# Attention-weight DRAM round trip split in two, and the last groups' expert-list scatters queued and paced through the early expert blocks

A Trainium2 kernel in Tile, reviewed for correctness before it was run.

## The reference

~~~python
import numpy as np
import jax
import jax.numpy as jnp
def _softmax(x, axis=-1):
    return jax.nn.softmax(x, axis=axis)
def _gelu(x):
    return jax.nn.gelu(x, approximate=True)
def _silu(x):
    return jax.nn.silu(x)
def _sigmoid(x):
    return jax.nn.sigmoid(x)
def _layernorm(x, axis=-1, eps=1e-05):
    m = jnp.mean(x, axis=axis, keepdims=True)
    v = jnp.var(x, axis=axis, keepdims=True)
    return (x - m) / jnp.sqrt(v + eps)
def _scatter_add(tgt, idx, src, axis=0):
    return tgt.at[idx].add(src)
def _segment_sum(src, seg, n):
    return jax.ops.segment_sum(src, seg, n)
kernel_name = 'mk_xattn_ffn_d1_seqx_r4_61b588'
def setup_inputs(seed: int=0):
    np.random.seed(seed)
    _w = jnp.asarray
    def _rec_inputs():
        import jax
        import jax.numpy as jnp
        _rk = jax.random.key(seed)
        x = 0.0002279 + 0.9999 * jax.random.normal(jax.random.fold_in(_rk, 1), (4, 1024, 256), jnp.float32)
        _lenS = 1024 - jax.random.randint(jax.random.fold_in(_rk, 7), (4,), 0, max(1, 1024 // 4) + 1, jnp.int32)
        _lenS2 = 77 - jax.random.randint(jax.random.fold_in(_rk, 8), (4,), 0, max(1, 77 // 4) + 1, jnp.int32)
        _ctx_1024P = jax.random.normal(jax.random.fold_in(_rk, 11), (4, 16, 256), jnp.float32)
        _ctx_1024c = jax.random.dirichlet(jax.random.fold_in(_rk, 511), 0.3 * jnp.ones((16,), jnp.float32), (4, 77))
        _ctx_1024t = jnp.einsum('bsk,bkd->bsd', _ctx_1024c, _ctx_1024P)
        _ctx_1024t = _ctx_1024t * jax.lax.rsqrt(jnp.mean(jnp.square(_ctx_1024t)) + 1e-12) * 0.953939
        ctx_1024 = -0.000392918 + 0.999932 * (_ctx_1024t + 0.3 * jax.random.normal(jax.random.fold_in(_rk, 611), (4, 77, 256), jnp.float32))
        fside_Bx16_0 = 0.119436 + 0.907674 * jax.random.normal(jax.random.fold_in(_rk, 12), (4, 16), jnp.float32)
        return (x, ctx_1024, fside_Bx16_0)
    x, ctx_1024, fside_Bx16_0 = _rec_inputs()
    def _L0_xattn_setup():
        import jax, jax.numpy as jnp
        import numpy as np
        DIM = 256
        HEADS = 16
        DIM_HEAD = 64
        INNER = HEADS * DIM_HEAD
        EPS = 1e-05
        def layernorm(x, w, b):
            mu = jnp.mean(x, axis=-1, keepdims=True)
            var = jnp.mean(jnp.square(x - mu), axis=-1, keepdims=True)
            return (x - mu) * jax.lax.rsqrt(var + EPS) * w + b
        key = jax.random.key(seed)
        ks = jax.random.split(key, 9)
        b, n1, n2 = (4, 1024, 64)
        x = jax.random.normal(ks[0], (b, n1, DIM), dtype=jnp.float32)
        latents = jax.random.normal(ks[1], (b, n2, DIM), dtype=jnp.float32)
        shift = jax.random.normal(ks[2], (b, HEADS), dtype=jnp.float32)
        scale = jax.random.normal(ks[3], (b, HEADS), dtype=jnp.float32)
        s = 1.0 / np.sqrt(DIM)
        Wq = jax.random.normal(ks[4], (DIM, INNER), dtype=jnp.float32) * s
        Wkv = jax.random.normal(ks[5], (DIM, 2 * INNER), dtype=jnp.float32) * s
        Wout = jax.random.normal(ks[6], (INNER, DIM), dtype=jnp.float32) * (1.0 / np.sqrt(INNER))
        ln1_w = jnp.ones((DIM,), jnp.float32)
        ln1_b = jnp.zeros((DIM,), jnp.float32)
        ln2_w = jnp.ones((DIM,), jnp.float32)
        ln2_b = jnp.zeros((DIM,), jnp.float32)
        return {'x': x, 'latents': latents, 'shift': shift, 'scale': scale, 'ln1_w': ln1_w, 'ln1_b': ln1_b, 'ln2_w': ln2_w, 'ln2_b': ln2_b, 'Wq': Wq, 'Wkv': Wkv, 'Wout': Wout}
    _L0_xattn_all = _L0_xattn_setup()
    _L0_xattn_in = {k: v for k, v in _L0_xattn_all.items() if k in ('ln1_w', 'ln1_b', 'ln2_w', 'ln2_b', 'Wq', 'Wkv', 'Wout')}
    del _L0_xattn_all
    def _L0_ffn_setup():
        import jax, jax.numpy as jnp
        import numpy as np
        NUM_EXPERTS_TOTAL = 9
        TOP_K = 2
        key = jax.random.key(seed)
        k0, k1, k2, k3, k4 = jax.random.split(key, 5)
        B, S, H, I = (2, 512, 256, 704)
        E = NUM_EXPERTS_TOTAL
        x = jax.random.normal(k0, (B, S, H), dtype=jnp.float32)
        Wr = jax.random.normal(k1, (H, E), dtype=jnp.float32) * 0.02
        Wg = jax.random.normal(k2, (E, H, I), dtype=jnp.float32) * 0.02
        Wu = jax.random.normal(k3, (E, H, I), dtype=jnp.float32) * 0.02
        Wd = jax.random.normal(k4, (E, I, H), dtype=jnp.float32) * 0.02
        return {'x': x, 'Wr': Wr, 'Wg': Wg, 'Wu': Wu, 'Wd': Wd}
    _L0_ffn_all = _L0_ffn_setup()
    _L0_ffn_in = {k: v for k, v in _L0_ffn_all.items() if k in ('Wr', 'Wg', 'Wu', 'Wd')}
    del _L0_ffn_all
    return {'x': x, 'ctx_1024': ctx_1024, 'fside_Bx16_0': fside_Bx16_0, 'L0_xattn_ln1_w': _L0_xattn_in['ln1_w'], 'L0_xattn_ln1_b': _L0_xattn_in['ln1_b'], 'L0_xattn_ln2_w': _L0_xattn_in['ln2_w'], 'L0_xattn_ln2_b': _L0_xattn_in['ln2_b'], 'L0_xattn_Wq': _L0_xattn_in['Wq'], 'L0_xattn_Wkv': _L0_xattn_in['Wkv'], 'L0_xattn_Wout': _L0_xattn_in['Wout'], 'L0_ffn_Wr': _L0_ffn_in['Wr'], 'L0_ffn_Wg': _L0_ffn_in['Wg'], 'L0_ffn_Wu': _L0_ffn_in['Wu'], 'L0_ffn_Wd': _L0_ffn_in['Wd']}
def reference(x, ctx_1024, fside_Bx16_0, L0_xattn_ln1_w, L0_xattn_ln1_b, L0_xattn_ln2_w, L0_xattn_ln2_b, L0_xattn_Wq, L0_xattn_Wkv, L0_xattn_Wout, L0_ffn_Wr, L0_ffn_Wg, L0_ffn_Wu, L0_ffn_Wd):
    import jax
    import jax.numpy as jnp
    def _L0_xattn_ref(x, latents, shift, scale, ln1_w, ln1_b, ln2_w, ln2_b, Wq, Wkv, Wout):
        import jax, jax.numpy as jnp
        import numpy as np
        DIM = 256
        HEADS = 16
        DIM_HEAD = 64
        INNER = HEADS * DIM_HEAD
        EPS = 1e-05
        def layernorm(x, w, b):
            mu = jnp.mean(x, axis=-1, keepdims=True)
            var = jnp.mean(jnp.square(x - mu), axis=-1, keepdims=True)
            return (x - mu) * jax.lax.rsqrt(var + EPS) * w + b
        b = x.shape[0]
        xn = layernorm(x, ln1_w, ln1_b)
        ln = layernorm(latents, ln2_w, ln2_b)
        q = ln @ Wq
        kv = xn @ Wkv
        k, v = jnp.split(kv, 2, axis=-1)
        q = q.reshape(b, -1, HEADS, DIM_HEAD)
        k = k.reshape(b, -1, HEADS, DIM_HEAD)
        v = v.reshape(b, -1, HEADS, DIM_HEAD)
        q = q * (1.0 + scale[:, None, :, None]) + shift[:, None, :, None]
        attn_scale = DIM_HEAD ** (-0.5)
        qk = jnp.einsum('bihd,bjhd->bhij', q.astype(jnp.float32), k.astype(jnp.float32)) * attn_scale
        attn = jax.nn.softmax(qk, axis=-1).astype(v.dtype)
        out = jnp.einsum('bhij,bjhd->bihd', attn, v)
        out = out.reshape(b, -1, INNER)
        return out @ Wout
    def _L0_ffn_ref(x, Wr, Wg, Wu, Wd):
        import jax, jax.numpy as jnp
        import numpy as np
        NUM_EXPERTS_TOTAL = 9
        TOP_K = 2
        B, S, H = x.shape
        E = NUM_EXPERTS_TOTAL
        T = B * S
        logits = jnp.einsum('bsh,he->bse', x, Wr)
        probs = jax.nn.softmax(logits, axis=-1)
        topk_w, topk_idx = jax.lax.top_k(probs, TOP_K)
        topk_w = topk_w / jnp.sum(topk_w, axis=-1, keepdims=True)
        xf = x.reshape(T, H)
        wf = topk_w.reshape(T, TOP_K)
        idxf = topk_idx.reshape(T, TOP_K)
        cw = jnp.zeros((T, E), dtype=x.dtype).at[jnp.arange(T)[:, None], idxf].add(wf)
        gate = jax.nn.silu(jnp.einsum('th,ehi->tei', xf, Wg))
        hidden = gate * jnp.einsum('th,ehi->tei', xf, Wu)
        out = jnp.einsum('tei,eih,te->th', hidden, Wd, cw)
        return out.reshape(B, S, H)
    x = x + _L0_xattn_ref(ctx_1024, _layernorm(x, axis=-1), fside_Bx16_0, fside_Bx16_0, L0_xattn_ln1_w, L0_xattn_ln1_b, L0_xattn_ln2_w, L0_xattn_ln2_b, L0_xattn_Wq, L0_xattn_Wkv, L0_xattn_Wout)
    x = x + _L0_ffn_ref(_layernorm(x, axis=-1), L0_ffn_Wr, L0_ffn_Wg, L0_ffn_Wu, L0_ffn_Wd)
    return x
_drawn_inputs = setup_inputs
def setup_inputs(seed=0):
    import zlib
    import numpy as np
    out = dict(_drawn_inputs(seed))
    spreads = {'L0_xattn_ln1_w': (1.0, 0.2),
     'L0_xattn_ln1_b': (0.0, 0.1),
     'L0_xattn_ln2_w': (1.0, 0.2),
     'L0_xattn_ln2_b': (0.0, 0.282)}
    factors = {'L0_ffn_Wr': 3.867, 'L0_ffn_Wg': 3.44, 'L0_ffn_Wu': 3.399, 'L0_ffn_Wd': 3.408}
    for name, (base, spread) in spreads.items():
        noise = np.random.default_rng([zlib.crc32(name.encode()), seed]).standard_normal(out[name].shape)
        drawn = base * np.exp(spread * noise) if base else spread * noise
        out[name] = jnp.asarray(drawn.astype(out[name].dtype))
    for name, factor in factors.items():
        out[name] = (out[name] * factor).astype(out[name].dtype)
    return out
~~~

## The kernel before

This version passed the check below.

Parts that the change does not touch are left out, as marked.

~~~python
from contextlib import ExitStack
import concourse.bass as bass
import concourse.tile as tile
from concourse import mybir
from concourse.masks import make_identity
from concourse._compat import with_exitstack
F32 = mybir.dt.float32
I32 = mybir.dt.int32
U32 = mybir.dt.uint32
AF = mybir.ActivationFunctionType
ALU = mybir.AluOpType
AX = mybir.AxisListType
P = 128
EPS = 1e-5
NOWHERE = 1 << 20
@with_exitstack
def kernel_body(
    ctx: ExitStack,
    tc: tile.TileContext,
    x: bass.AP,
    ctx_in: bass.AP,
    fside: bass.AP,
# ... lines 23 to 34 left out
):
    nc = tc.nc
    B, N, D = x.shape
    J = ctx_in.shape[1]
    H = fside.shape[1]
    INNER = wq.shape[1]
    DH = INNER // H
    E, _, FF = wg.shape
    C = D // P
    NP = H // 2
    TOK = B * N
    TB = 512
    NS = TB // P
    NG = TOK // TB
    GPB = N // TB
    NF = FF // P
    FT = FF - NF * P
    HJ = H * J
    JA = 64
    JR = J - JA
    NR = 2
    HR = H // NR
    KC = NP + NR
    W = 16
    N2 = NP // 2
    NA = KC * P
    DE = D + E
    HB = TB // J
# ... lines 63 to 66 left out
    ATT_SCALE = DH**-0.5
    U = P // 2
    HMAX = (2 * TOK + E * (U - 1)) // U
    NPAIR = -((3 * E - 2 * TOK // U) // 4)
    FLEX = (E + 1) // 2
    NONE = (HMAX - 4 * NPAIR) // 2 - FLEX
    RARE = 1
    LP = TOK + 3 * P
    ROWS = E * LP + (NONE + 1) * P
    assert ROWS % P == 0 and LP % 2 == 0
    G_EARLY = NG - 4
    EARLY = 6
# ... lines 79 to 83 left out
    const = ctx.enter_context(tc.tile_pool(name="const", bufs=1))
    dram = ctx.enter_context(tc.tile_pool(name="dram", bufs=1, space=bass.MemoryType.DRAM))
    y_d = dram.tile([TOK, D], F32, name="y_d")
    u_d = dram.tile([P, NP * DE], F32, name="u_d")
    a_d = [dram.tile([P, NA], F32, name=f"a_d{i}") for i in range(2)]
    list_d = dram.tile([ROWS, 2], I32, name="list_d")
    ident = const.tile([P, P], F32, name="ident")
    make_identity(nc, ident)
    eps_t = const.tile([P, 1], F32, name="eps_t")
    nc.vector.memset(eps_t, EPS)
    ones = const.tile([P, P], F32, name="ones")
    nc.vector.memset(ones, 1.0)
    seen = const.tile([P, E], F32, name="seen")
    nc.vector.memset(seen, 0.0)
    tab = ctx.enter_context(tc.tile_pool(name="tab", bufs=1))
    ps_mm = ctx.enter_context(tc.tile_pool(name="ps_mm", bufs=5, space=bass.MemoryType.PSUM))
    ps_sc = ctx.enter_context(tc.tile_pool(name="ps_sc", bufs=1, space=bass.MemoryType.PSUM))
    assert len(banks) == 3
    stat = ctx.enter_context(tc.tile_pool(name="stat", bufs=4))
# ... lines 103 to 105 left out
    BH = B // 2
    def mm_tile(name):
        return ps_mm.tile([P, TB], F32, tag="mm", name=name)
    turn_of = [0]
    def bank_tile(name):
# ... lines 111 to 114 left out
        return ps_sc.tile([P, TB], F32, tag=f"sc{k}", name=name)
# ... lines 116 to 121 left out
    for i in (1, 0):
        apool = halves[i].enter_context(tc.tile_pool(name=f"apool{i}", bufs=1))
        g_half[i] = apool.tile([P, BH, C, HJ + E], F32, name=f"g{i}")
        u_half[i] = apool.tile([P, BH, KC, DE], F32, name=f"u{i}")
    g_sb = [g_half[b // BH][:, b % BH] for b in range(B)]
    u_sb = [u_half[b // BH][:, b % BH] for b in range(B)]
    WARM = 8
# ... lines 129 to 136 left out
    rank = const.tile([P, NS, E], F32, name="rank")
    base = const.tile([P, NS, E], F32, name="base")
# ... lines 139 to 141 left out
    def moments(src, n, name):
        k = src.shape[1]
        st = stat.tile([P, k, 6], F32, tag="bn", name=f"bn_{name}")
        mv = stat.tile([P, k, 2], F32, tag="mv", name=f"mv_{name}")
# ... lines 146 to 152 left out
    def open_attention():
        for name, bufs in (("xpool", 4), ("qpool", 2), ("rpool", 2)):
            pools[name] = attention.enter_context(tc.tile_pool(name=name, bufs=bufs, side="right"))
        q = pools["qpool"]
        zs.extend(q.tile([P, D], F32, name=f"z{i}", bufs=1) for i in range(2))
        an_of.append(q.tile([P, NA], F32, name="an", bufs=1))
# ... lines 159 to 163 left out
    def load_x(g):
        xg[g] = pools["xpool"].tile([P, NS, D], F32, tag="x", name=f"x{g}")
        nc.sync.dma_start(out=xg[g], in_=x_v[g])
    zscale, zstats = {}, {}
    def query_stats(g, s):
        if g not in zstats:
            zstats[g] = stat.tile([P, NS, 6], F32, tag="bnq", name=f"bn_q{g}", bufs=2)
        return nc.vector.bn_stats(zstats[g][:, s, :], xg[g][:, s, :])
    def query_variance(g):
        st = zstats.pop(g)
        mv = stat.tile([P, NS, 2], F32, tag="mvq", name=f"mv_q{g}", bufs=3)
        for s in range(NS):
            nc.vector.bn_aggr(mv[:, s, :], st[:, s, :])
        var = stat.tile([P, NS], F32, tag="qvar", name=f"qvar{g}")
        nc.vector.tensor_scalar(var, mv[:, :, 1], 1.0 + EPS, EPS * EPS, ALU.mult, ALU.add)
        zscale[g] = [mv, var]
    def query_root(g):
        sd = stat.tile([P, NS], F32, tag="qsd", name=f"qsd{g}")
        nc.scalar.activation(sd, zscale[g][1], AF.Sqrt)
        zscale[g].append(sd)
    def off_mean(name, g, mv, r):
        o = stat.tile([P, NS], F32, tag=name, name=f"{name}{g}")
        nc.vector.scalar_tensor_tensor(o, mv[:, :, 0], -1.0, r, ALU.mult, ALU.mult)
        return o
    def query_scale(g):
        mv, _, sd = zscale[g]
        r = stat.tile([P, NS], F32, tag="qr", name=f"qr{g}")
# ... lines 191 to 200 left out
    def query_turn(i):
# ... lines 202 to 205 left out
        zT = zTs[i] = pools["qpool"].tile([P, C, P], F32, tag="zT", name=f"zT{i}")
        nc.scalar.copy(zT.rearrange("p c t -> p (c t)"), pz[:, : C * P])
    def scores(i, k):
        zT = zTs[i]
        h, n = banks[k]
        if k == 0:
            nmx[i] = stat.tile([P, H], F32, tag="mx", name=f"mx{i}")
        psc = pscs[k] = ps_sc.tile([P, TB], F32, tag=f"sc{k}", name=f"psc{i}_{k}")
# ... lines 214 to 223 left out
    def exponentials(i, k):
        h, n = banks[k]
        if k == 0:
            exs[i] = pools["qpool"].tile([P, H, J], F32, tag="ex", name=f"ex{i}")
            sms[i] = stat.tile([P, H], F32, tag="sm", name=f"sm{i}")
# ... lines 229 to 233 left out
    def queries_logits(i):
        g, s = divmod(i, NS)
        if s == 0:
            lgs[g] = pools["rpool"].tile([P, NS, E], F32, tag="lg", name=f"lg{g}")
# ... lines 238 to 242 left out
    def attention_weights(i):
        ex, sm = exs.pop(i), sms.pop(i)
        rs = stat.tile([P, H], F32, tag="rs", name=f"rs{i}")
        nc.vector.reciprocal(rs, sm)
# ... lines 247 to 256 left out
            ALU.mult,
        )
    Q = 32
    NQ = P // Q
    def weights_turn(i):
        turned = pools["qpool"].tile([P, NQ, Q, KC], F32, tag="anT", name=f"anT{i}", bufs=1)
        nc.vector.transpose(
            turned.rearrange("p q t k -> p q k t"), an_of[0].rearrange("p (k q t) -> p q k t", q=NQ, t=Q)
        )
        aT = aTs[i] = pools["qpool"].tile([P, NQ, Q * KC], F32, tag="aT", name=f"aT{i}")
        there = a_d[i % 2]
        nc.sync.dma_start(out=there, in_=turned.rearrange("p q t k -> p (q t k)"))
        by_key = there.rearrange("(a i) (q m) -> q i a m", i=Q, q=NQ)
        for q in range(NQ):
            nc.sync.dma_start(out=aT[q * Q : (q + 1) * Q], in_=by_key[q])
    pos = {}
    def values(i):
        b = i // NS // GPB
        aT = aTs.pop(i).rearrange("p a (t k) -> p (a t) k", k=KC)
        po = pos[i] = mm_tile(f"po{i}")
        for n in range(KC):
# ... lines 278 to 280 left out
    def attended(i):
        g, s = divmod(i, NS)
        po = pos.pop(i)
        nc.vector.tensor_tensor(xg[g][:, s, :], po[:, :D], xg[g][:, s, :], ALU.add)
        nc.vector.tensor_tensor(lgs[g][:, s, :], po[:, D:DE], lgs[g][:, s, :], ALU.add)
    def residual_stats(i):
        g, s = divmod(i, NS)
        if s == 0:
            fstats[g] = stat.tile([P, NS, 6], F32, tag="bnf", name=f"bn_f{g}", bufs=2)
        nc.vector.bn_stats(fstats[g][:, s, :], xg[g][:, s, :])
    vsides = ExitStack()
    vside = vsides.enter_context(tc.tile_pool(name="vside", bufs=1))
    with ExitStack() as kvs:
        kside = kvs.enter_context(tc.tile_pool(name="kside", bufs=1))
        crows = kside.tile([2, D], F32, name="crows")
        frows = kside.tile([2, B, NP], F32, name="frows")
# ... lines 297 to 299 left out
        junk = const.tile([P, 1], F32, name="junk")
        nc.scalar.activation(junk, eps_t, AF.Sqrt)
        wrow = kside.tile([P, D], F32, name="wrow")
        wq_sb = kside.tile([P, C, INNER], F32, name="wq_sb")
        wk_sb = kside.tile([P, C, INNER], F32, name="wk_sb")
        QT = 4
        brow = vside.tile([P, NP // QT, B * J], F32, name="brow")
        wv_sb = vside.tile([P, C, INNER], F32, name="wv_sb")
        wo_sb = vside.tile([P, NP, DE], F32, name="wo_sb")
        cx = kside.tile([P, B, D], F32, name="cx")
        wq_v = wq.rearrange("(c p) n -> p c n", p=P)
        quarter = INNER // 4
        for i in range(2):
            at = slice(i * BH, (i + 1) * BH)
            nc.sync.dma_start(out=cx[:J, at], in_=ctx_in[at].rearrange("b j d -> j b d"))
        nc.sync.dma_start(out=wk_sb, in_=wkv[:, :INNER].rearrange("(c p) n -> p c n", p=P))
        nc.sync.dma_start(out=wq_sb, in_=wq_v)
        nc.sync.dma_start(out=wv_sb, in_=wkv[:, INNER:].rearrange("(c p) n -> p c n", p=P))
        nc.sync.dma_start(out=wo_sb[:, :, :D], in_=wout.rearrange("(n p) d -> p n d", p=P))
        qb = kside.tile([P, C, P // QT], F32, name="qb")
        nc.gpsimd.memset(qb, 0.0)
        nc.gpsimd.dma_start(out=qb[:, :, 0], in_=ln2_b.rearrange("(c p) -> p c", p=P))
        wr_sb = vside.tile([P, C, E], F32, name="wr_sb")
        wr_last = vside.tile([P, E], F32, name="wr_last")
        nc.gpsimd.dma_start(out=wr_sb, in_=wr.rearrange("(c p) e -> p c e", p=P))
        nc.gpsimd.dma_start(out=wr_last, in_=wr[D - 1 : D, :].to_broadcast([P, E]))
        fill = kside.tile([P, ROWS * 2 // P], I32, name="fill")
        nc.gpsimd.memset(fill, NOWHERE)
        nc.gpsimd.dma_start(out=list_d.rearrange("(p n) t -> p (n t)", p=P), in_=fill)
        cst = kside.tile([P, B, 6], F32, name="cst")
        cmv = kside.tile([P, B, 2], F32, name="cmv")
# ... lines 331 to 334 left out
        csd = kside.tile([P, B], F32, name="csd")
        cr = kside.tile([P, B], F32, name="cr")
        cm = kside.tile([P, B], F32, name="cm")
        nc.scalar.activation(csd[:J], cmv[:J, :, 1], AF.Sqrt, bias=eps_t[:J])
        wqT = kside.tile([P, NP, D], F32, name="wqT")
        cT = vside.tile([P, C, B * J], F32, name="cT")
        cwb = kside.tile([P, C, 2], F32, name="cwb")
# ... lines 342 to 347 left out
        two = kside.tile([2, 2, P // 2], F32, name="two")
# ... lines 349 to 358 left out
        wlast = kside.tile([P, NP], F32, name="wlast")
# ... lines 360 to 375 left out
        cn = kside.tile([P, B, D], F32, name="cn")
# ... lines 377 to 407 left out
        shift = kside.tile([P, NP, B], F32, name="shift")
        scale1 = kside.tile([P, NP, B], F32, name="scale1")
# ... lines 410 to 417 left out
        cfold_all = kside.tile([P, NP, P // QT], F32, name="cfold")
# ... lines 419 to 423 left out
        TURN = NP - NP // 2
        kT = kside.tile([P, NP, B * J], F32, name="kT")
        kTs = kside.tile([P, NP, B * J], F32, name="kTs")
# ... lines 427 to 445 left out
        crow = kside.tile([P, D], F32, name="crow")
        cq = kside.tile([P, NP], F32, name="cq")
# ... lines 448 to 475 left out
        wz = vside.tile([P, C, E], F32, name="wz")
        WC = 32
        wc_all = vside.tile([P, C, WC], F32, name="wc")
        nc.vector.memset(wc_all, 0.0)
        wc = wc_all[:, :, :E]
        mean = vside.tile([P, E], F32, name="mean")
# ... lines 482 to 494 left out
        vals = vside.tile([P, NP, B, JA], F32, name="vals")
        vrem = vside.tile([P, NP, B, W], F32, name="vrem")
        urem = vside.tile([P, NP, DE], F32, name="urem")
        first = nc.gpsimd.memset(vrem, 0.0)
        tc.add_manual_dep(
# ... lines 500 to 503 left out
        before = const.tile([P, P], F32, name="before")
# ... lines 505 to 508 left out
        tok_i = const.tile([P, NS], I32, name="tok_i")
        nc.gpsimd.iota(tok_i, pattern=[[1, NS]], base=0, channel_multiplier=NS)
        def wide_iota(name, pattern, shape):
            i = kside.tile(shape, I32, name=f"{name}_i")
            nc.gpsimd.iota(i, pattern=pattern, base=0, channel_multiplier=0)
            return i, tab.tile(shape, F32, name=name)
        NU = TOK // U
        steps_i, steps = wide_iota("steps", [[0, E], [U, NU]], [P, E, NU])
        num_i, num = wide_iota("num", [[1, NPAIR], [0, E]], [P, NPAIR, E])
        lane_i = tab.tile([P, 1], I32, name="lane_i")
        nc.gpsimd.iota(lane_i, pattern=[[0, 1]], base=0, channel_multiplier=1)
        lane, lower, upper, lane_half, *nowhere = (
            tab.tile([P, 1], F32, name=n)
# ... lines 522 to 531 left out
        PAD = 8
        sums = {}
        for name in ("early", "pair", "one", "flex"):
            sums[name] = [tab.tile([P, PAD + E], F32, name=f"{name}_sum{k}") for k in range(5)]
# ... lines 536 to 581 left out
        wopool = kvs.enter_context(tc.tile_pool(name="wopool", bufs=1))
        woT = wopool.tile([P, C, INNER], F32, name="woT")
        wl = wopool.tile([2 * WC, TB], F32, name="wl")
# ... lines 585 to 622 left out
        def quarters_of(n, name, left, new):
            pus = [new(f"{name}_{t}") for t in range(2)]
            for k in range(2):
                for t, pu in enumerate(pus):
# ... lines 627 to 630 left out
                    )
            return pus
        def first_keys(b, n, new):
            pus = quarters_of(n, f"pu{b}_{n}", lambda m: vals[:, m, b, :], new)
# ... lines 635 to 642 left out
        def other_keys_there():
            nc.sync.dma_start(out=u_d, in_=urem.rearrange("p n d -> p (n d)"))
        def other_keys_placed(b):
            rows = u_d.rearrange("(k b w) (n m) -> k b (w n) m", b=B, w=W, n=N2)
            for k in range(2):
                nc.sync.dma_start(
                    out=u_sb[b][64 * k : 64 * k + 64, NP:, :],
                    in_=rows[k, b].rearrange("p (t d) -> p t d", t=2),
# ... lines 651 to 661 left out
        QB = TB // P
# ... lines 663 to 688 left out
        queries_logits(0)
        fill((0, 1))
        for n in range(N2):
            other_keys(n)
        other_keys_there()
        for b in range(B):
            other_keys_placed(b)
        attention_weights(0)
        weights_turn(0)
        fill((0, 2), (0, 3))
    left = {(i, k): [(i, k)] if k else [(i, 3), (i, 0)] for i in range(1, B) for k in range(3)}
    sent = []
    def after(i, others, reason):
        for other in others:
            tc.add_manual_dep(
                i.ins, other.ins.name,
                mybir.DependencyInfo(mybir.DependencyClass.Sync, mybir.DependencyReason.DATA),
                reason=reason,
            )
    PRODUCT = "product"
    wide = [P, NS, E]
    routed = {}
    def small(g, name, shape=(P, NS), dt=F32):
        return pools["rpool"].tile(list(shape), dt, tag=f"r_{name}", name=f"r_{name}{g}")
    def over(t):
        return t.unsqueeze(2).to_broadcast(wide)
    def residual(g):
        nc.sync.dma_start(out=out_v[g], in_=xg[g])
        mv = stat.tile([P, NS, 2], F32, tag="mvf", name=f"mv_f{g}", bufs=2)
        st = fstats.pop(g)
        for s in range(NS):
            yield nc.vector.bn_aggr(mv[:, s, :], st[:, s, :])
# ... lines 721 to 724 left out
    def logits(g):
        v = nc.vector
        r = routed[g]["r"] = small(g, "r")
        yield v.reciprocal(r, routed[g]["sd"])
        lg = lgs.pop(g)
        yield v.tensor_tensor(lg, lg, over(r), ALU.mult)
        mx, pb = small(g, "mx"), small(g, "pb", wide)
# ... lines 732 to 736 left out
    def normalised(g):
        y = pools["rpool"].tile([P, NS, D], F32, tag="y", name=f"y{g}", bufs=1)
        r = routed[g]["r"]
        o = off_mean("fo", g, routed[g]["mv"], r)
        for s in range(NS):
# ... lines 742 to 744 left out
            )
        nc.sync.dma_start(out=y_d.rearrange("(g p s) d -> g p s d", p=P, s=NS)[g], in_=y)
    def choices(g):
        v = nc.vector
# ... lines 749 to 772 left out
        yield v.tensor_tensor(seen, cums[:, NS - 1, :], sel[:, NS - 1, :], ALU.add)
        tg = small(g, "tg", (P, NS), I32)
        nc.gpsimd.tensor_scalar(tg, tok_i, g * TB, None, ALU.add)
        entries = []
        for k in range(2):
            entry = small(g, f"entry{k}", (P, NS, 2))
            entries.append(entry)
            nc.gpsimd.tensor_copy(entry.bitcast(I32)[:, :, 0], tg)
            yield v.tensor_tensor(entry[:, :, 1], m[k], rb, ALU.mult)
        routed[g].update(o=o, sel=sel, cums=cums, entries=entries)
    def ranks(g):
        pp = routed[g]["pp"] = mm_tile(f"pp{g}")
        sel, cums = routed[g]["sel"], routed[g]["cums"]
        nc.tensor.matmul(
            pp[:, : NS * E], before, sel.rearrange("p s e -> p (s e)"), start=True, stop=False
        )
        nc.tensor.matmul(
            pp[:, : NS * E], ones, cums.rearrange("p s e -> p (s e)"), start=False, stop=True
        )
    def places(g):
        v = nc.vector
        o, pp, entries = (routed[g][k] for k in ("o", "pp", "entries"))
        at = small(g, "at", wide)
        yield v.tensor_tensor(
            at, pp[:, : NS * E].rearrange("p (s e) -> p s e", s=NS), base, ALU.add
        )
        for k in range(2):
            yield v.tensor_tensor(o[k], o[k], at, ALU.mult)
            place, place_i = small(g, f"pl{k}"), small(g, f"pli{k}", (P, NS), I32)
            yield v.tensor_reduce(place, o[k], AX.X, ALU.add)
            yield v.tensor_copy(place_i, place)
            for s in range(NS):
                i = nc.gpsimd.indirect_dma_start(
                    out=list_d[:, :],
                    out_offset=bass.IndirectOffsetOnAxis(ap=place_i[:, s : s + 1], axis=0),
                    in_=entries[k].bitcast(I32)[:, s, :], in_offset=None,
                    bounds_check=E * LP - 1, oob_is_err=False,
                )
                for other in sent:
                    tc.declare_no_dep(i.ins, other.ins, reason="other places of the lists")
                sent.append(i)
    def row(name):
        return tab.tile([P, E], F32, name=name)
    def count_of(name):
        yield PRODUCT
        pc = mm_tile(f"pc_{name}")
        nc.tensor.matmul(pc[:, :E], ones, seen, start=True, stop=True)
        count = tabs[f"{name}_count"] = row(f"{name}_count")
        yield nc.vector.tensor_copy(count, pc[:, :E])
    tabs = {}
    def place(name, src, n, step, size, shift=None, halves=False):
# ... lines 824 to 833 left out
        past = tab.tile([P, n, E], F32, name=f"{name}_past")
# ... lines 835 to 837 left out
        ef = tab.tile([P, n], F32, name=f"{name}_ef")
        yield v.tensor_reduce(ef, past, AX.X, ALU.add)
        ei = tab.tile([P, n], I32, name=f"{name}_ei")
        yield v.tensor_scalar(ef, ef, float(E - 1), None, ALU.min)
        yield v.tensor_copy(ei, ef)
        weight = row(f"{name}_weight")
        if shift is None:
            yield v.tensor_scalar(weight, src, -float(step), float(size), ALU.mult, ALU.add)
        else:
# ... lines 847 to 851 left out
        at = tab.tile([P, n], F32, name=f"{name}_at")
        yield v.tensor_reduce(at, past, AX.X, ALU.add)
        yield v.scalar_tensor_tensor(at, num[:, :n, 0], float(step), at, ALU.mult, ALU.add)
        if shift is None:
            yield v.tensor_scalar(at, at, lane[:, 0:1], None, ALU.add)
        else:
            first = tab.tile([P, 1], F32, name=f"{name}_first")
# ... lines 859 to 862 left out
        if halves:
            two = at.rearrange("p (m h) -> p m h", h=2)
            n //= 2
            at = tab.tile([P, n], F32, name=f"{name}_both")
            yield v.tensor_scalar(at, two[:, :, 1], upper, None, ALU.mult)
            yield v.scalar_tensor_tensor(at, two[:, :, 0], lower, at, ALU.mult, ALU.add)
        ai = tab.tile([P, n], I32, name=f"{name}_ai")
# ... lines 870 to 878 left out
    def early_blocks():
# ... lines 880 to 883 left out
        begun = tab.tile(list(ends.shape), F32, name="early_begun")
# ... lines 885 to 887 left out
        yield v.tensor_reduce(full, begun, AX.X, ALU.add)
        yield from place("early", full, EARLY, P, LP // 2)
        yield from within("early", full, EARLY, taken)
    def late_blocks():
        v = nc.vector
# ... lines 893 to 914 left out
        total = tab.tile([P, 1], I32, name="flex_total")
        yield v.tensor_copy(total, tabs["flex_ends"][:, E - 1 : E])
        tabs["flex_total"] = total
    LEAD = 2
    NB_W, NB_Y = LEAD + 2, LEAD + 1
    TS = 2 * P
    FA = 4 * P
    FB = FF - FA
    LAST_PAIRS = NPAIR - EARLY - (NONE + FLEX - RARE)
    blocks = [(2, i, "early") for i in range(EARLY)]
    made = {"one": 0, "flex": 0}
    for i in range(NPAIR - EARLY):
        blocks.append((2, i, "pair"))
        if i < NPAIR - EARLY - LAST_PAIRS:
            kind = "flex" if i % 3 == 1 and made["flex"] < FLEX - RARE else "one"
            blocks.append((1, made[kind], kind))
            made[kind] += 1
    assert made == {"one": NONE, "flex": FLEX - RARE} and RARE == 1 and LAST_PAIRS > 3
    NBLK = len(blocks)
    blocks.append((1, FLEX - RARE, "flex"))
    lists = {1: list_d[:, :], 2: list_d.rearrange("(r h) t -> r (h t)", h=2)}
    wgus, downs, xTs, cos = {}, {}, {}, {}
    hids, wds, yins, ids = [], [], [], []
    late = {}
    def of(tiles, j):
        return tiles[j % len(tiles)] if j < NBLK else late[id(tiles)]
    def open_late():
        attention.close()
        pool = ctx.enter_context(tc.tile_pool(name="late", bufs=1, side="right"))
# ... lines 944 to 949 left out
        ):
            late[key] = pool.tile(shape, F32, name=name)
        for t in (late["d2"], late[id(wds)]):
            nc.gpsimd.memset(t[0:64, NF, :], 0.0)
        for key in (id(yins), "co"):
            nc.gpsimd.memset(late[key], 0.0)
    def open_experts():
        for name, bufs in (("wpool", LEAD + 1), ("fpool", 1), ("spool", 2)):
            pools[name] = ctx.enter_context(tc.tile_pool(name=name, bufs=bufs))
        f = pools["fpool"]
        hids.extend(f.tile([P, NF + 1, TS], F32, name=f"hid{i}") for i in range(2))
        wds.extend(f.tile([P, NF + 1, D], F32, name=f"wd{i}") for i in range(NB_W))
        yins.extend(f.tile([P, 2, D], F32, name=f"yin{i}") for i in range(NB_Y))
        ids.extend(f.tile([P, b[0], 2], I32, name=f"ids{j}") for j, b in enumerate(blocks))
        for t in hids + wds:
            nc.gpsimd.memset(t[0:64, NF, :], 0.0)
        for t in yins:
            nc.gpsimd.memset(t, 0.0)
    partly = []
    def weights(j, in_parts=False):
        _, i, kind = blocks[j]
        w = late["w"] if j >= NBLK else pools["wpool"].tile(
# ... lines 972 to 974 left out
        wgus[j] = (w, late["w2"]) if two else (w,)
        downs[j] = (of(wds, j), late["d2"]) if two else (of(wds, j),)
        at = 2 * i if two else i
        parts = load(tabs[kind][0][0:1, at : at + 1], w, downs[j][0])
        if in_parts:
            partly.append(parts)
        else:
            advance(parts)
    def weights_upper(j):
        _, i, kind = blocks[j]
        if kind == "flex":
            advance(load(tabs[kind][0][0:1, 2 * i + 1 : 2 * i + 2], late["w2"], late["d2"]))
    def load(number, w, d):
        e = nc.values_load(number, engines=[mybir.EngineType.SP], min_val=0, max_val=E - 1)
        wg_v = wg.rearrange("e (c p) f -> e p c f", p=P)[bass.ds(e, 1)].rearrange("o p c f -> (o p) c f")
        wu_v = wu.rearrange("e (c p) f -> e p c f", p=P)[bass.ds(e, 1)].rearrange("o p c f -> (o p) c f")
        nc.sync.dma_start(out=w[:, :, 0:FF], in_=wg_v)
        yield True
        nc.sync.dma_start(out=w[:, :, FF : FF + FT], in_=wu_v[:, :, NF * P :])
        nc.sync.dma_start(out=w[:, :, FF + FT : FF + FB], in_=wu_v[:, :, FA : NF * P])
        nc.sync.dma_start(out=w[:, :, FF + FB :], in_=wu_v[:, :, 0:FA])
        yield True
        nc.sync.dma_start(
            out=d[:, 0:NF, :],
            in_=wd[bass.ds(e, 1), 0 : NF * P, :].rearrange("o (f p) d -> p (o f) d", p=P),
        )
        nc.sync.dma_start(
            out=d[64:128, NF, :], in_=wd[bass.ds(e, 1), NF * P : FF, :].rearrange("o p d -> (o p) d")
        )
        yield True
    def gather(dst, src, offsets, bound=None):
        kw = {} if bound is None else dict(bounds_check=bound - 1, oob_is_err=False)
        return nc.gpsimd.indirect_dma_start(
            out=dst, out_offset=None, in_=src,
            in_offset=bass.IndirectOffsetOnAxis(ap=offsets, axis=0), **kw,
        )
    def tokens(j):
        nh, i, kind = blocks[j]
        got = gather(
            ids[j].rearrange("p h t -> p (h t)"), lists[nh], tabs[kind][1][:, i : i + 1]
        )
        if j in (0, EARLY):
            after(got, sent, "all places of the lists")
    def inputs(j):
        for h in range(blocks[j][0]):
            bound = TOK if j >= EARLY else G_EARLY * TB
            gather(of(yins, j)[:, h, :], y_d[:bound, :], ids[j][:, h, 0:1], bound)
    def turned_tile(j):
        xT = xTs[j] = late["xT"] if j >= NBLK else pools["spool"].tile(
            [P, C, TS], F32, tag="xT", name=f"xT{j}"
        )
        return xT
    def turning(j):
        nh, xT = blocks[j][0], turned_tile(j)
        for a in range(0, P, Q):
            for q in range(0, P, Q):
                yield nc.vector.transpose(
                    xT[q : q + Q].rearrange("p c (h t) -> p h c t", t=P)[:, :nh, :, a : a + Q],
                    of(yins, j)[a : a + Q].rearrange("p h (c d) -> p h c d", d=P)[
                        :, :nh, :, q : q + Q
                    ],
                )
    def turn(j):
        nh, xT = blocks[j][0], turned_tile(j)
        px = ps_sc.tile([P, TB], F32, tag="sc0", name=f"px{j}").rearrange("p (c t) -> p c t", c=C)
        for c in range(C):
            for h in range(nh):
                nc.tensor.transpose(
                    px[:, c, h * P : (h + 1) * P], of(yins, j)[:, h, c * P : (c + 1) * P], ident
                )
        nc.scalar.copy(xT[:, :, : nh * P], px[:, :, : nh * P])
    UP = [FF + FB + f * P for f in range(FA // P)] + [FF + FT + f * P for f in range(NF - FA // P)]
    def hidden_pair(j, also={}, upcoming=iter(())):
        (w,), xT, hid = wgus.pop(j), xTs.pop(j), hids[j % 2]
        for f in range(NF + 1):
            pg = mm_tile(f"pg{j}_{f}").rearrange("p (g t) -> p g t", g=2)
            for g, at in enumerate((f * P, UP[f]) if f < NF else (f * P,)):
                for c in range(C):
                    nc.tensor.matmul(
                        pg[:, g, :], w[:, c, at : at + P], xT[:, c, :],
                        start=(c == 0), stop=(c == C - 1),
                    )
            sl = pools["spool"].tile([P, TS], F32, tag="sl", name=f"sl{j}_{f}")
            if f < NF:
                nc.scalar.activation(sl, pg[:, 0, :], AF.Silu)
                nc.vector.tensor_tensor(hid[:, f, :], pg[:, 1, :], sl, ALU.mult)
            else:
                nc.scalar.activation(sl[64:128, :], pg[0:64, 0, :], AF.Silu)
                nc.vector.tensor_tensor(
                    hid[64:128, NF, :], pg[64:128, 0, :], sl[64:128, :], ALU.mult
                )
            pump()
            if f > 1:
                advance(upcoming, 4)
            for fn in also.get(f, ()):
                fn()
    hss = {}
    def lanes(of_experts):
        n = P // len(of_experts)
        return [slice(h * n, (h + 1) * n) for h in range(len(of_experts))]
    def hidden_one(j, upcoming=iter(())):
        ws, xT = wgus.pop(j), xTs.pop(j)
        hs = hss[j] = late["hs"] if j >= NBLK else pools["spool"].tile(
            [P, FF], F32, tag="hs", name=f"hs{j}", bufs=1
# ... lines 1079 to 1088 left out
        nc.scalar.activation(hs[:, :FA], pgs["g"], AF.Silu)
        advance(upcoming, 8)
        nc.vector.tensor_tensor(hs[:, :FA], pgs["u"], hs[:, :FA], ALU.mult)
        nc.scalar.activation(hs[:, FA:], pgs["b"][:, :FB], AF.Silu)
# ... lines 1093 to 1098 left out
    def hidden_turn(j):
        hs, hid = hss.pop(j), of(hids, j)
        for k in range(0, NF + 1, 3):
            ph = mm_tile(f"ph{j}_{k}")
# ... lines 1103 to 1106 left out
            if k:
                nc.vector.tensor_copy(hid[:, k : k + 3, :P], src)
            else:
                nc.scalar.copy(hid[:, k : k + 3, :P], src)
    def down(j):
        ds, hid, nh = downs.pop(j), of(hids, j), blocks[j][0]
        co = cos[j] = late["co"] if j >= NBLK else pools["spool"].tile(
            [P, 2, D], F32, tag="co", name=f"co{j}", bufs=3
        )
        for h in range(nh):
            po = down_tile(j, h)
            for f in range(NF + 1):
                for d, rows in zip(ds, lanes(ds)):
                    at = slice(h * P + rows.start, h * P + rows.stop)
                    nc.tensor.matmul(
                        po[rows, :D], hid[:, f, at], d[:, f, :], start=(f == 0), stop=(f == NF)
                    )
            nc.vector.tensor_scalar(
                co[:, h, :], po[:, :D], ids[j].bitcast(F32)[:, h, 1:2], None, ALU.mult
            )
    def down_tile(j, h):
        po_next[0] = 3 - po_next[0]
        return ps_sc.tile([P, TB], F32, tag=f"sc{po_next[0]}", name=f"po{j}_{h}")
    def split(j):
        if blocks[j][2] != "flex":
            return
        alone[j] = pools["fpool"].tile([P, 2], I32, name=f"alone{j}")
        for h, off in enumerate((nowhere[1], nowhere[0])):
            nc.vector.tensor_scalar(alone[j][:, h : h + 1], ids[j][:, 0, 0:1], off, None, ALU.add)
    def rows_of(j, h, rows):
        return alone[j][:, rows.start // U : rows.start // U + 1] if j in alone else ids[j][:, h, 0:1]
    alone = {}
    def rounds_of(j):
        n = 2 if blocks[j][2] == "flex" else 1
        return [(j, rows) for rows in lanes(range(n))]
    def adding(j, rows):
        sent = []
        for h in range(blocks[j][0]):
            i = nc.gpsimd.indirect_dma_start(
                out=out_r, out_offset=bass.IndirectOffsetOnAxis(ap=rows_of(j, h, rows), axis=0),
                in_=cos[j][:, h, :], in_offset=None, bounds_check=TOK - 1, oob_is_err=False,
# ... lines 1148 to 1152 left out
    STEP, HOLD = 12, 3
# ... lines 1154 to 1168 left out
    ahead = {"weights": 0, "inputs": 0, "tokens": 0, "weights_upper": 0}
    def fetch(in_parts=False):
        end = NBLK if late_ready() else EARLY
        for name, fn, lead in (
# ... lines 1173 to 1184 left out
    def late_ready():
        return "flex_total" in tabs
    def advance(what, n=None):
        for _ in range(n) if n is not None else iter(int, 1):
            if next(what, None) is None:
# ... lines 1190 to 1199 left out
    def listed(g):
        yield PRODUCT
        ranks(g)
        yield from places(g)
    N_SUB = NG * NS
    LAG = 3
    chosen, early = None, None
    for i in range(N_SUB + 1):
        g, s = divmod(i, NS)
        now_on = i < N_SUB
        d = i - LAG
        gr, sr = divmod(i - LAG + 1, NS)
        q = gr - 1
        if now_on:
            if 0 < i < N_SUB - 1:
                query(i + 1)
# ... lines 1216 to 1219 left out
        if i > 1:
            attention_weights(i - 1)
        if now_on and i:
            scores(i, 1)
            fill(*left.get((i, 1), ()))
            exponentials(i, 1)
        if i > 1:
            weights_turn(i - 1)
        if now_on:
            if i:
                scores(i, 2)
# ... lines 1231 to 1240 left out
        if d > 0:
            residual_stats(d - 1)
        if gr >= 0 and sr == 1 and q > 0:
            ranks(q - 1)
        if i - LAG + 1 == (G_EARLY + 1) * NS + 2:
            early = early_blocks()
            advance(early, 2)
        if d >= 0:
            values(d)
        if s == 0 and 0 < g and g + 1 < NG:
            query_scale(g + 1)
        if s == 1 and g + 2 < NG:
            load_x(g + 2)
        if s == 3 and g + 2 < NG:
            for k in range(NS):
                query_stats(g + 2, k)
        if gr >= 0 and sr == 0 and q > 0:
            advance(chosen)
        if gr >= 0 and sr == 1:
            if g + 2 < NG:
                query_variance(g + 2)
            if q >= 0:
                advance(residual(q))
                root(q)
            if g + 2 < NG:
                query_root(g + 2)
            nc.scalar.activation(junk, eps_t, AF.Exp)
            if q > 0:
                advance(places(q - 1))
        if gr >= 0 and sr == 2 and q >= 0:
            advance(logits(q))
            exponential(q)
            advance(normalised(q))
        if early is not None:
            if advance(early, 9):
                early = None
                now[0] = -1
                fetch(in_parts=True)
        elif partly and advance(partly[0], 1):
            partly.pop(0)
        if gr >= 0 and sr == 3 and q >= 0:
            chosen = choices(q)
            advance(chosen, 14)
        if d >= 0:
            attended(d)
        if i == BH * GPB * NS + LAG - 1:
            halves[0].close()
            open_experts()
    for parts in partly:
        advance(parts)
    def listed_second_last():
        yield from choices(NG - 2)
        yield from listed(NG - 2)
    def late_values(i):
        residual_stats(i - 1)
        values(i)
        attended(i)
    def last_values():
        late_values(N_SUB - 1)
        residual_stats(N_SUB - 1)
        rest.append(routing(NG - 1))
        rest.append(late_blocks())
    rest.append(listed_second_last())
    in_first = {0: [lambda: late_values(N_SUB - 2)], 3: [last_values], 4: [lambda: turn(1)]}
    LAST = NBLK - 1
    RARE_AT = NBLK - LAST_PAIRS
    assert all(blocks[j][2] != "flex" for j in range(RARE_AT - 2, NBLK))
    for j in range(LAST):
        now[0] = j
        if j == EARLY:
            assert not rest
            open_late()
        fetch()
        if j == EARLY + 1:
            count = nc.values_load(
                tabs["flex_total"][0:1, 0:1], min_val=0, max_val=2 * FLEX
# ... lines 1317 to 1320 left out
        if j == RARE_AT:
            weights(NBLK)
            weights_upper(NBLK)
        upcoming = turning(j + 1) if j >= EARLY else iter(())
        if blocks[j][0] == 2:
            hidden_pair(j, {} if j else in_first, upcoming)
        else:
            hidden_one(j, upcoming)
        if 0 < j < EARLY:
            turn(j + 1)
        advance(upcoming)
        if j:
            split(j + 1)
# ... lines 1334 to 1338 left out
        if j == RARE_AT:
# ... lines 1340 to 1345 left out
            rare = rounds_of(NBLK)
        elif j > RARE_AT and rare:
            adding(*rare.pop(0))
    assert not rare
    hidden_pair(LAST, {1: [lambda: down(LAST - 1), lambda: adding(*rounds_of(LAST - 1)[0])]})
    down(LAST)
    adding(*rounds_of(LAST)[0])
_INS = [
# ... lines 1354 to 1358 left out
_OUTS = [((4, 1024, 256), "float32")]
def kernel(**inputs):
# ... lines 1361 to 1367 left out
    for name in _INS:
        a = _np.ascontiguousarray(inputs[name])
        arrays[f"in_{name}_dram"] = a
        args.append(nc.dram_tensor(f"in_{name}_dram", a.shape, _mybir.dt.from_np(a.dtype), kind="ExternalInput").ap())
    for i, (shape, dtype) in enumerate(_OUTS):
        dt = _mybir.dt.from_np(_np.dtype(dtype))
        args.append(nc.dram_tensor(f"out_{i}_dram", shape, dt, kind="ExternalOutput").ap())
# ... lines 1375 to 1380 left out
~~~

## The change

The write of the turned attention weights to `a_d` stays where it was. The four reads back into `aT` move to the end of the trip, so that they do not sit in the SP queue waiting for an `aT` slot ahead of other loads. The list scatters of the last three groups go into a `pending` queue and leave one at a time, each behind a Vector product of an early expert block, so that they do not arrive on the Pool queue as a burst. Whatever is still queued is flushed before the first late block reads its list, and the weight loads issued in parts pause on the last attention trip.

~~~diff
--- before.py
+++ after.py
@@ -262,11 +262,12 @@
         turned = pools["qpool"].tile([P, NQ, Q, KC], F32, tag="anT", name=f"anT{i}", bufs=1)
         nc.vector.transpose(
             turned.rearrange("p q t k -> p q k t"), an_of[0].rearrange("p (k q t) -> p q k t", q=NQ, t=Q)
         )
+        nc.sync.dma_start(out=a_d[i % 2], in_=turned.rearrange("p q t k -> p (q t k)"))
+    def weights_back(i):
         aT = aTs[i] = pools["qpool"].tile([P, NQ, Q * KC], F32, tag="aT", name=f"aT{i}")
         there = a_d[i % 2]
-        nc.sync.dma_start(out=there, in_=turned.rearrange("p q t k -> p (q t k)"))
         by_key = there.rearrange("(a i) (q m) -> q i a m", i=Q, q=NQ)
         for q in range(NQ):
             nc.sync.dma_start(out=aT[q * Q : (q + 1) * Q], in_=by_key[q])
     pos = {}
@@ -694,8 +695,9 @@
         for b in range(B):
             other_keys_placed(b)
         attention_weights(0)
         weights_turn(0)
+        weights_back(0)
         fill((0, 2), (0, 3))
     left = {(i, k): [(i, k)] if k else [(i, 3), (i, 0)] for i in range(1, B) for k in range(3)}
     sent = []
     def after(i, others, reason):
@@ -801,17 +803,27 @@
             place, place_i = small(g, f"pl{k}"), small(g, f"pli{k}", (P, NS), I32)
             yield v.tensor_reduce(place, o[k], AX.X, ALU.add)
             yield v.tensor_copy(place_i, place)
             for s in range(NS):
-                i = nc.gpsimd.indirect_dma_start(
-                    out=list_d[:, :],
-                    out_offset=bass.IndirectOffsetOnAxis(ap=place_i[:, s : s + 1], axis=0),
-                    in_=entries[k].bitcast(I32)[:, s, :], in_offset=None,
-                    bounds_check=E * LP - 1, oob_is_err=False,
-                )
-                for other in sent:
-                    tc.declare_no_dep(i.ins, other.ins, reason="other places of the lists")
-                sent.append(i)
+                pending.append((place_i, entries[k], s))
+                if g < NG - 3:
+                    scatter()
+    pending = []
+    def scatter(behind=None):
+        if not pending:
+            return
+        place_i, entry, s = pending.pop(0)
+        i = nc.gpsimd.indirect_dma_start(
+            out=list_d[:, :],
+            out_offset=bass.IndirectOffsetOnAxis(ap=place_i[:, s : s + 1], axis=0),
+            in_=entry.bitcast(I32)[:, s, :], in_offset=None,
+            bounds_check=E * LP - 1, oob_is_err=False,
+        )
+        if behind is not None:
+            after(i, [behind], "the lists' places go out one by one")
+        for other in sent:
+            tc.declare_no_dep(i.ins, other.ins, reason="other places of the lists")
+        sent.append(i)
     def row(name):
         return tab.tile([P, E], F32, name=name)
     def count_of(name):
         yield PRODUCT
@@ -1009,8 +1021,10 @@
             in_offset=bass.IndirectOffsetOnAxis(ap=offsets, axis=0), **kw,
         )
     def tokens(j):
         nh, i, kind = blocks[j]
+        while j == EARLY and pending:
+            scatter()
         got = gather(
             ids[j].rearrange("p h t -> p (h t)"), lists[nh], tabs[kind][1][:, i : i + 1]
         )
         if j in (0, EARLY):
@@ -1056,9 +1070,11 @@
                     )
             sl = pools["spool"].tile([P, TS], F32, tag="sl", name=f"sl{j}_{f}")
             if f < NF:
                 nc.scalar.activation(sl, pg[:, 0, :], AF.Silu)
-                nc.vector.tensor_tensor(hid[:, f, :], pg[:, 1, :], sl, ALU.mult)
+                made = nc.vector.tensor_tensor(hid[:, f, :], pg[:, 1, :], sl, ALU.mult)
+                if j or f > 3:
+                    scatter(made)
             else:
                 nc.scalar.activation(sl[64:128, :], pg[0:64, 0, :], AF.Silu)
                 nc.vector.tensor_tensor(
                     hid[64:128, NF, :], pg[64:128, 0, :], sl[64:128, :], ALU.mult
@@ -1275,10 +1291,12 @@
             if advance(early, 9):
                 early = None
                 now[0] = -1
                 fetch(in_parts=True)
-        elif partly and advance(partly[0], 1):
+        elif partly and now_on and advance(partly[0], 1):
             partly.pop(0)
+        if i > 1:
+            weights_back(i - 1)
         if gr >= 0 and sr == 3 and q >= 0:
             chosen = choices(q)
             advance(chosen, 14)
         if d >= 0:
~~~

## The check

The check is the build for the chip, then a run in the instruction-level simulator with its race detector on. The run must end, and the outputs must be finite and agree with the reference within bounds. The ways it can end:

A. it passes
B. a data race: two accesses to the same memory (SBUF, PSUM or DRAM) that nothing orders, a PSUM bank conflict among them
C. a semaphore race: a wait that different increments can meet, or an increment or clear that is not ordered with a wait and can change what the wait sees
D. deadlock or hang: instructions wait on each other for ever, whether the build finds the cycle, the simulator stops, or the run times out
E. NaN or inf turns up in an output or on the way
F. wrong values: finite, but they differ from the reference by more than the check allows
G. a read of memory that was never written or still holds another tile's data, or an access out of bounds
H. the build refuses the kernel: no space, an operand or instruction that the hardware rules do not allow, or a check of the builder such as low-precision accumulation
I. the chip stops the program with an error

## The review, before the run

**List scatters against list reads (riskiest).** Besides the prefill, the writers of `list_d` are the scatters and the readers are `tokens(j)`. Groups 0–4 satisfy `g < NG - 3` with NG = 8. They append and pop at once from an empty queue, as before. Early blocks need only groups 0–3, so `tokens(0)` still follows every place it reads. Later scatters write ranks past those full blocks.

Groups 5, 6 and 7 queue 8 scatters each, 24 in all. `hidden_pair` offers one chance at j=0 (f=4) and five per block for j=1..5, which makes 26. `places(5)` runs at i=31 and group 6 joins around block 0 or 1. Group 7 would have to join as late as block 4 for chances to run out. `while j == EARLY and pending: scatter()` empties any remainder before `after(got, sent, ...)`. `tokens(EARLY)` therefore waits for all of them.

**Least trusted place: the flush.** Flushed scatters carry no `behind`. `tokens(7)` onward have no explicit `after`. If dependency tracking kept only the last whole-tile writer, `tokens(7)` would have no edge of its own to the earlier scatters. The Trainium skill's DMA page says that sharing a queue does not order two DMAs, so a wait for the scatters is needed. The visible start of `adding` appears to use the same per-round `sent` scheme, and successive rounds there update shared output rows. That suggests overlapping writers stay in the history, but part of the function is left out, so this stays the main doubt.

**`rpool` slots (bufs=2).** `entry{k}` and `pli{k}` of group 7 reuse group 5's slots. Those are freed by scatters 1–4 (k=0) and 5–8 (k=1), the last behind the product of j=2, f=1. That product needs `pg`, `sl`, `xT` and weights. None of these needs group 7's entries.

`pp7` shares the ordered "mm" tag with `pg`. It depends only on `sel` and `cums` and is released by `at`, before any `place_i`. `seen` and the late tables do not read entries either, so no cycle is found. The old code already let `aT(i-1)` wait for a reader later in the code.

**Pool closing.** `open_late()` closes `attention`, and with it `rpool`, at j=6. The 24 scatters fit in the 26 chances before that point, so none should read a closed pool.

**`aT` and `a_d`.** `weights_turn(i-1)` and `weights_back(i-1)` share the guard `i > 1`. Item 0 is done in the setup. `values(i-3)` now precedes `weights_back(i-1)`, so two `aT` buffers suffice without a forward wait. At i=32, `weights_back(31)` still runs, and `values(30)` and `values(31)` come in block 0. `a_d[i % 2]` is rewritten two trips later, after its reads in code order, and it is a tracked DRAM tile.

**Partial loads.** `now_on` only skips i=32. `for parts in partly: advance(parts)` finishes the rest before any block starts.

**Manual edges.** `after(i, [behind], ...)` points from the later scatter to an earlier Vector instruction, in the direction already used for `tokens`. The local `made` in `hidden_pair` hides an outer dict that the function does not use.

**Race between scatters.** `declare_no_dep` still covers every pair, and each scatter writes distinct ranks.

**Safe by inspection.** No new tile, shape, dtype or PSUM bank appears. `list_d` is prefilled with `NOWHERE`, so no unwritten row is read. The arithmetic is unchanged.

Chances: A 71%, B 13%, C 1%, D 6%, E 1%, F 4%, G 2%, H 2%, I 0%.

Forecast: A.

## The result

The version deadlocked.

~~~text
DeadlockException: Deadlock detected!
Tile r_entry17_4134 (needed by I-4135, InstTensorCopy from kernel.py::782) is waiting for a slot of tag 'r_entry1' of pool 'rpool' (bufs=2); all of that tag's slots are held by r_entry15_3675, r_entry16_3928.
Tile sl2_0_4212 (needed by I-4213, InstActivation from kernel.py::1073) is waiting for a slot of tag 'sl' of pool 'spool' (bufs=2); all of that tag's slots are held by sl1_4_4142, sl1_5_4151.
Tile pp7_4240 (needed by I-4241, InstMatmult from kernel.py::788) is waiting for a slot of tag 'mm' of pool 'ps_mm' (bufs=5); all of that tag's slots are held by pg1_4_4137, pg1_5_4148, pg2_0_4207, pg2_1_4218, pg2_2_4229.
Tile wgu5_4313 (needed by I-4324, InstDMACopy from kernel.py::1003) is waiting for a slot of tag 'wgu' of pool 'wpool' (bufs=3); all of that tag's slots are held by wgu2_3833, wgu3_3986, wgu4_4184.
If the tiles on a line above must be live at the same time, raise bufs= for their tag or give some of them another tag.
  line 1393, in kernel: with _tile.TileContext(nc) as tc:
~~~

## The repair

A later version passed the same check. Against the failing version:

~~~diff
--- before.py
+++ after.py
@@ -799,19 +799,19 @@
             at, pp[:, : NS * E].rearrange("p (s e) -> p s e", s=NS), base, ALU.add
         )
         for k in range(2):
             yield v.tensor_tensor(o[k], o[k], at, ALU.mult)
             place, place_i = small(g, f"pl{k}"), small(g, f"pli{k}", (P, NS), I32)
             yield v.tensor_reduce(place, o[k], AX.X, ALU.add)
             yield v.tensor_copy(place_i, place)
             for s in range(NS):
                 pending.append((place_i, entries[k], s))
-                if g < NG - 3:
+                if g != NG - 3:
                     scatter()
     pending = []
     def scatter(behind=None):
         if not pending:
             return
         place_i, entry, s = pending.pop(0)
         i = nc.gpsimd.indirect_dma_start(
             out=list_d[:, :],
             out_offset=bass.IndirectOffsetOnAxis(ap=place_i[:, s : s + 1], axis=0),
@@ -1016,20 +1016,18 @@
         yield True
     def gather(dst, src, offsets, bound=None):
         kw = {} if bound is None else dict(bounds_check=bound - 1, oob_is_err=False)
         return nc.gpsimd.indirect_dma_start(
             out=dst, out_offset=None, in_=src,
             in_offset=bass.IndirectOffsetOnAxis(ap=offsets, axis=0), **kw,
         )
     def tokens(j):
         nh, i, kind = blocks[j]
-        while j == EARLY and pending:
-            scatter()
         got = gather(
             ids[j].rearrange("p h t -> p (h t)"), lists[nh], tabs[kind][1][:, i : i + 1]
         )
         if j in (0, EARLY):
             after(got, sent, "all places of the lists")
     def inputs(j):
         for h in range(blocks[j][0]):
             bound = TOK if j >= EARLY else G_EARLY * TB
             gather(of(yins, j)[:, h, :], y_d[:bound, :], ids[j][:, h, 0:1], bound)
@@ -1066,19 +1064,19 @@
                 for c in range(C):
                     nc.tensor.matmul(
                         pg[:, g, :], w[:, c, at : at + P], xT[:, c, :],
                         start=(c == 0), stop=(c == C - 1),
                     )
             sl = pools["spool"].tile([P, TS], F32, tag="sl", name=f"sl{j}_{f}")
             if f < NF:
                 nc.scalar.activation(sl, pg[:, 0, :], AF.Silu)
                 made = nc.vector.tensor_tensor(hid[:, f, :], pg[:, 1, :], sl, ALU.mult)
-                if j or f > 3:
+                for _ in range(0 if not j and f < 4 else 2 if not j else len(pending)):
                     scatter(made)
             else:
                 nc.scalar.activation(sl[64:128, :], pg[0:64, 0, :], AF.Silu)
                 nc.vector.tensor_tensor(
                     hid[64:128, NF, :], pg[64:128, 0, :], sl[64:128, :], ALU.mult
                 )
             pump()
             if f > 1:
                 advance(upcoming, 4)
~~~

## Which parts matter

Each of these was run through the same check:

- only the part of the repair at lines 808 to 808 (from `if g < NG - 3:`) of the failing version: passed the check
- only the part of the repair at lines 1025 to 1026 (from `while j == EARLY and pending:`) of the failing version: deadlocked, as before
- only the part of the repair at lines 1075 to 1075 (from `if j or f > 3:`) of the failing version: passed the check

## Why

**The fault.** Two lines of the change combine. `if g < NG - 3:` leaves the eight scatters of group 5 in `pending`. `if j or f > 3:` then lets them out one per product. Each scatter reads `entry` and so keeps its `rpool` slot taken. The `r_entry1` tag has two slots, so group 7's `entry1` needs group 5's slot back.

**The count.** `places(5)` is reached at i=31, before block 0, so eight scatters are waiting: four for k=0, then four for k=1. With NF = 5, the product branch runs for f=0..4. Block 0 releases one scatter (f=4) and block 1, f=0..3 releases four more. That is five, the fifth being k=1, s=0. Scatters 6, 7 and 8 follow the products of block 1 f=4, block 2 f=0 and block 2 f=1.

**Waiter and holder.** The waiter is I-4135, the Pool copy into `r_entry17` (group 7, k=1). Its tile is numbered 4134 and `pg1_4` is 4137, so it is written before block 1, f=4. The last readers of `r_entry15` are scatters 6–8, all written later. The slot is therefore freed only by work that comes after the claim. Scatters 1–4 are written earlier, which fits the message naming no wait on `r_entry0`.

**How the loop closes.** Between I-4135 and tile 4137 there is room for one instruction. In the code that is Vector's `yield v.tensor_tensor(entry[:, :, 1], m[k], rb, ALU.mult)`, into the same unplaced tile. Next on Vector comes the product of block 1, f=4. The message shows that product did not complete:

- `sl1_4` and `pg1_4` are still held.
- `sl2_0` therefore waits, so the product of block 2, f=0 cannot run.
- Scatter 6, behind the product that did not complete, and scatter 7 therefore never leave, `r_entry15` stays taken, and I-4135 waits for ever.

`pp7` behind five held `mm` slots is downstream: two of block 1 and three of block 2. So is `wgu5` behind `wgu2`.

**The repair, by the runs.**

- **Line 808 alone passed.** With `if g != NG - 3:`, each of the eight appends of `places(6)` pops the front of the queue. At most eight scatters of group 5 are there, so all are written by the end of `places(6)`. That precedes group 7's entries if `rest` is served in order, and the code that serves it is left out.
- **Line 1075 alone passed.** `len(pending)` at block 1, f=0 empties the queue before I-4135. The "2 if not j" alone would give 2 + 4 = 6 by then, still short of eight (not run).
- **Removing the flush at lines 1025–1026 alone deadlocked as before.** The flush belongs to `tokens(EARLY)` and has no part in this cycle.

Either effective line puts the last readers of group 5's entries before the claim. That is a cure: the wait then points only at earlier code. `weights_back` and the `now_on` test stay as they were in the repaired version and take no part in the cycle above.

**Not settled.** No line of the message names Vector, so its standing behind the entry write is inferred from the held tiles and the numbering. Scatters 6–8 are also Pool instructions written after I-4135 on Pool, so Pool's own order may close the loop as well. No run separates the two.

## On a chip

The build refuses the kernel, so nothing reaches a chip. The same instruction orders with the same waits would hang there too, since the Trainium skill's page "PSUM — Partial Sum Buffer" calls the Vector and GpSimd queues strict FIFO and its page "Debugging Trainium Hangs" lists an unsatisfiable set of waits as a cause of hangs. No chip run is shown.

## The review in hindsight

The review had the right tag and the right count: group 5's k=1 slot is freed by scatters 5–8, "the last behind the product of j=2, f=1". It went wrong at "None of these needs group 7's entries." That looked only at the product's operands. It did not ask what stands before that product on Vector and before the scatters on Pool: the two writes of group 7's entry, one on each engine.

It also never placed the claim in code order. `in_first` runs `last_values` at f=3 of block 0, and that call appends `routing(NG - 1)`. Group 7's entries could therefore come before j=2, f=1; the pump that sets the exact point is left out. The review treated only a late group 7 as a danger ("as late as block 4"), while an early one is what deadlocks.

The precedent "The old code already let `aT(i-1)` wait for a reader later in the code" does not carry over. There SP waits for a Tensor read. Here the later readers sit on the waiter's own engine and hang on products behind its partner write.

## What to carry to other kernels

When a change postpones the last reader of a pooled tile, take the next tile of that tag whose first write finds all of the tag's slots held, and check that the postponed reader is still written before that tile's first write. If it is not, follow what the reader waits for back through each engine's order, not only through its operands. Count queue pops at the point of the new claim rather than at the end: here there were enough chances overall, but only five of the eight needed had come. A flush placed after the claim did not help here: the failing version had one and deadlocked.
